# A change to a kernel

A Trainium2 kernel in Tile for eight cores. Each change is traced through the code before it is run; then its result is given, and at the end why.

## The inputs

From the reference program:

~~~python
kernel_name = 'mk_adj_resnorm_d2_adj_512_904aca'
~~~

The reference program's inputs, by name, type and shape, before any split over the cores:

~~~text
x: bfloat16 [128, 128, 512]
adj: bfloat16 [128, 128]
L0_gnn_Wq: bfloat16 [512, 512]
L0_gnn_bq: bfloat16 [512]
L0_gnn_Wk: bfloat16 [512, 512]
L0_gnn_bk: bfloat16 [512]
L0_gnn_Wv: bfloat16 [512, 512]
L0_gnn_bv: bfloat16 [512]
L0_gnn_Wo: bfloat16 [512, 512]
L0_gnn_bo: bfloat16 [512]
L1_gnn_Wq: bfloat16 [512, 512]
L1_gnn_bq: bfloat16 [512]
L1_gnn_Wk: bfloat16 [512, 512]
L1_gnn_bk: bfloat16 [512]
L1_gnn_Wv: bfloat16 [512, 512]
L1_gnn_bv: bfloat16 [512]
~~~

## The kernel

This version passes the check below.

~~~python
from contextlib import ExitStack
import concourse.bass as bass
from concourse import mybir
from concourse.libnrt import PhysicalAddress, get_dma_mask_from_physical, logical_to_physical_core_id
from concourse.masks import make_identity
AF = mybir.ActivationFunctionType
ALU = mybir.AluOpType
BF = mybir.dt.bfloat16
F32 = mybir.dt.float32
POOL = mybir.EngineType.Pool
SP = mybir.EngineType.SP
NB = 16
PHASES = [(0, 0, 2), (0, 2, 2), (1, 0, 2), (0, 4, 2), (1, 2, 2), (0, 6, 2), (1, 4, 2), (0, 8, 2), (1, 6, 2), (0, 10, 2), (1, 8, 2), (0, 12, 2), (1, 10, 2), (0, 14, 2), (1, 12, 2), (1, 14, 1), (1, 15, 1)]
COUNTS = {"pj": 2, "S": 2, "tp": 2, "U": 2, "xT": 5, "QT": 5, "KT": 5, "v": 14, "P": 4, "PM": 4, "O": 3, "OT": 2, "xc": 6, "y": 3, "st": 4}
LOOK = 1.5
GN = 256
PIECES = [(0, 2), (2, 2), (4, 2), (6, 2), (8, 2), (10, 2), (12, 2), (14, 1), (15, 1)]
NSB = 8
R_MIN, R_MAX = 1e-30, 1e30
LAT = 180
FW = 2
SELF = {"PE": 0, "ACT": 125, "DVE": 125, "POOL": 60}
def input_shard_spec():
    return {}
def rank0_of(arm):
    base = arm.logical - arm.logical % 8
    return logical_to_physical_core_id(base, arm.node_id_4)
class Op:
    __slots__ = ("eng", "durs", "dur", "fn", "deps", "acq", "rel", "prio", "start", "end", "ready", "seq")
class Planner:
    def __init__(self, pools):
        self.ops = []
        self.pools = pools
        self.slot_of = {}
        self.multi = {}
    def op(self, eng, dur, fn, deps=(), acq=(), rel=(), prio=0.0, ready=0.0):
        o = Op()
        o.durs = {eng: dur} if isinstance(eng, str) else dict(zip(eng, dur))
        o.eng = o.dur = None
        o.fn, o.deps, o.acq, o.rel, o.prio = fn, [d for d in deps if d], acq, rel, prio
        o.start = o.end = None
        o.ready = ready
        o.seq = len(self.ops)
        self.ops.append(o)
        return o
    def release_after(self, key, ops):
        self.multi[key] = list(ops)
    def plan(self):
        free = {p: [(0.0, i) for i in range(n)] for p, n in self.pools.items()}
        pool_of = {}
        eng_free = {}
        todo = {}
        for o in self.ops:
            for e in o.durs:
                todo.setdefault(e, []).append(o)
                eng_free[e] = 0.0
        for v in todo.values():
            v.sort(key=lambda o: (o.prio, o.seq))
        left = len(self.ops)
        def earliest(o, e):
            t = max(eng_free[e], o.ready)
            for d in o.deps:
                if d.end is None:
                    return None
                t = max(t, d.end + (SELF[e] if d.eng == e else LAT))
            need = {}
            for p, _ in o.acq:
                need[p] = need.get(p, 0) + 1
            for p, n in need.items():
                if len(free[p]) < n:
                    return None
                t = max(t, sorted(free[p])[n - 1][0])
            return t
        while left:
            best = None
            for e, lst in todo.items():
                cands = []
                for o in lst[:200]:
                    t = earliest(o, e)
                    if t is None:
                        continue
                    if len(o.durs) > 1:
                        other = min(max(t, eng_free[x]) + o.durs[x] for x in o.durs if x != e)
                        if other < t + o.durs[e]:
                            continue
                    cands.append((t, o))
                if not cands:
                    continue
                tmin = min(c[0] for c in cands)
                t, o = min((c for c in cands if c[0] <= tmin + 30), key=lambda c: (c[1].prio, c[1].seq))
                if best is None or t < best[0]:
                    best = (t, o, e)
            if best is None:
                raise RuntimeError("planner deadlock")
            t, o, e = best
            o.eng, o.dur = e, o.durs[e]
            o.start, o.end = t, t + o.dur
            eng_free[e] = o.end
            for p, k in o.acq:
                free[p].sort()
                _, n = free[p].pop(0)
                self.slot_of[k] = n
                pool_of[k] = p
            for k in o.rel:
                free[pool_of[k]].append((o.end + LAT, self.slot_of[k]))
            for k in [k for k, v in self.multi.items() if o in v]:
                if all(x.end is not None for x in self.multi[k]):
                    free[pool_of[k]].append((max(x.end for x in self.multi.pop(k)) + LAT, self.slot_of[k]))
            for x in o.durs:
                todo[x].remove(o)
            left -= 1
        return sorted(self.ops, key=lambda o: (o.start, o.seq))
def kernel(tc, ins, outs):
    nc = tc.nc
    out = outs[0]
    with ExitStack() as es:
        cpool = es.enter_context(tc.tile_pool(name="const", bufs=1))
        ppool = es.enter_context(tc.psum_pool(name="ps", bufs=1))
        recv = []
        for k, (i0, n) in enumerate(PIECES):
            if i0 < NB - NSB:
                recv.append(nc.dram_tensor(f"recv{k}", [7, 128, n, 512], BF)[:, :, :, :].rearrange("r p i d -> p r i d"))
            else:
                w = n * 512 + (FW if k == len(PIECES) - 1 else 0)
                recv.append(cpool.tile([128, 7, w], BF, name=f"recv{k}")[:])
        last = len(PIECES) - 1
        nc.gpsimd.memset(recv[last][:, :, 512:512 + FW], 1.0)
        cc = es.enter_context(tc.collective(replica_groups=[list(range(8))], shared_outs=recv, sems=len(PIECES)))
        def sb(name, shape, dt=BF):
            return cpool.tile(shape, dt, name=name)
        xs_all = sb("xs", [128, NB * 512 + FW])
        xs = xs_all[:, 0:NB * 512].rearrange("p (i d) -> p i d", d=512)
        okf = xs_all[:, NB * 512:NB * 512 + 1]
        last = len(PIECES) - 1
        rflag = recv[last][:, :, 512:513]
        nc.gpsimd.memset(xs_all[:, NB * 512:NB * 512 + FW], 1.0)
        x_in = ins["x"]
        pid = nc.sync.partition_id()
        W = {}
        for l in range(2):
            for n in ("Wq", "Wk", "Wv") + (("Wo",) if l == 0 else ()):
                W[l, n] = sb(f"w{l}{n}", [128, 4, 512])
        def load_w(l, n, eng):
            eng.dma_start(out=W[l, n][:], in_=ins[f"L{l}_gnn_{n}"][:, :].rearrange("(c p) n -> p c n", p=128))
        def load_x(i, n, eng):
            eng.dma_start(out=xs[:, i:i + n, :], in_=x_in[bass.ds(pid * NB + i, n)].rearrange("b p d -> p b d"))
        adj = sb("adj", [128, 128])
        bcol = sb("bcol", [128, 3, 4])
        bo_b = sb("bo_b", [128, 512])
        bv1_b = sb("bv1_b", [128, 512])
        wz = sb("wz", [128, 512])
        nc.vector.memset(wz[:], 0.0)
        def load_b(i, n):
            nc.sync.dma_start(out=bcol[:, i, :], in_=ins[n][:].rearrange("(c p) -> p c", p=128))
        for c in range(4):
            nc.scalar.dma_start(out=W[0, "Wv"][:, c, :], in_=ins["L0_gnn_Wv"][c * 128:(c + 1) * 128, :])
        load_x(0, 1, nc.sync)
        load_x(1, 1, nc.sync)
        load_x(2, 1, nc.sync)
        load_x(3, 1, nc.sync)
        load_b(0, "L0_gnn_bq")
        load_w(0, "Wq", nc.sync)
        load_w(0, "Wk", nc.scalar)
        nc.scalar.dma_start(out=adj[:], in_=ins["adj"][:, :])
        load_b(2, "L0_gnn_bv")
        load_w(0, "Wo", nc.sync)
        load_x(4, 4, nc.sync)
        nc.sync.dma_start(out=bo_b[:], in_=ins["L0_gnn_bo"][:].unsqueeze(0).broadcast_to([128, 512]))
        load_b(1, "L1_gnn_bq")
        nc.sync.dma_start(out=bv1_b[:], in_=ins["L1_gnn_bv"][:].unsqueeze(0).broadcast_to([128, 512]))
        for n in ("Wq", "Wk", "Wv"):
            load_w(1, n, nc.sync)
        load_x(8, 4, nc.sync)
        load_x(12, 4, nc.sync)
        nc.scalar.preload_act_table_set("natural_log_exp_and_others")
        ident = sb("ident", [128, 128])
        make_identity(nc, ident[:])
        bqs = sb("bqs", [128, 2, 4], F32)
        eps = sb("eps", [128, 1], F32)
        nc.gpsimd.memset(eps[:], 1e-5)
        RI = sb("RI", [128, 2 * NB, 8], F32)
        bvw = sb("bvw", [128, 4, 128])
        c0 = sb("c0", [128, 512])
        mk = [sb(f"mk{l}", [128, 128]) for l in range(2)]
        adjT = sb("adjT", [128, 128])
        SH = {
            "pj": lambda i: ppool.tile([128, 512], F32, name=f"pj{i}"),
            "S": lambda i: ppool.tile([128, 4, 128], F32, name=f"S{i}"),
            "tp": lambda i: ppool.tile([128, 4, 128], BF, name=f"tp{i}"),
            "U": lambda i: ppool.tile([128, 4, 65], F32, name=f"U{i}"),
            "xT": lambda i: sb(f"xT{i}", [128, 4, GN]),
            "QT": lambda i: sb(f"QT{i}", [128, 4, GN]),
            "KT": lambda i: sb(f"KT{i}", [128, 4, GN]),
            "v": lambda i: sb(f"v{i}", [128, 8, 65]),
            "P": lambda i: sb(f"P{i}", [128, 4, 128]),
            "PM": lambda i: sb(f"PM{i}", [128, 4, 128]),
            "O": lambda i: sb(f"O{i}", [128, 512]),
            "OT": lambda i: sb(f"OT{i}", [128, 4, 128]),
            "xc": lambda i: sb(f"xc{i}", [128, 512]),
            "y": lambda i: sb(f"y{i}", [128, 512]),
            "st": lambda i: sb(f"st{i}", [128, 12], F32),
        }
        tiles = {p: [mk_(i) for i in range(COUNTS[p])] for p, mk_ in SH.items()}
        for v in tiles["v"]:
            nc.gpsimd.memset(v[:, :, 64:65], 1.0)
        P = Planner(COUNTS)
        def T(*key):
            return tiles[key[0]][P.slot_of[key]]
        def evac(e, dst, src):
            if e == "ACT":
                nc.scalar.activation(dst, src, AF.Copy)
            else:
                nc.vector.tensor_copy(dst, src)
        def A(*key):
            return (key[0], key)
        def warm(n):
            t = T("pj", "warm")
            for _ in range(n):
                nc.tensor.matmul(t[:], lhsT=wz[:, 0:128], rhs=wz[:], start=True, stop=True)
        warm_op = P.op("PE", 2600, lambda: warm(6), acq=[A("pj", "warm")], prio=-9)
        P.op("PE", 900, lambda: warm(3), deps=[warm_op], rel=[("pj", "warm")], prio=-2.995)
        T_LOAD = {0: 2800, 1: 4500, 2: 4900, 3: 5300}
        for i in range(4, 16):
            T_LOAD[i] = 13000 if i < 8 else (20500 if i < 12 else 22000)
        T_W = {(0, "Wv"): 3700, (0, "Wq"): 7200, (0, "Wk"): 8800, (0, "Wo"): 11000, (1, "Wq"): 16000, (1, "Wk"): 17500, (1, "Wv"): 19000}
        def prep_dve():
            nc.vector.tensor_scalar_mul(bqs[:, 0, :], bcol[:, 0, :], 0.125)
        def prep_dve1():
            nc.vector.tensor_scalar_mul(bqs[:, 1, :], bcol[:, 1, :], 0.125)
        o_bqs = P.op("DVE", 100, prep_dve, prio=-2.5, ready=6000)
        P.op("DVE", 100, prep_dve1, prio=1, ready=16000)
        def prep_adj():
            t = T("tp", "adj")
            nc.tensor.transpose(t[:, 0, :], adj[:], ident[:])
        o_adjT = P.op("PE", 100, prep_adj, acq=[A("tp", "adj")], prio=-3, ready=9500)
        def prep_mask():
            t = T("tp", "adj")
            nc.vector.tensor_scalar(mk[0][:], t[:, 0, :], 1.0, None, ALU.is_equal)
            nc.vector.tensor_scalar(mk[1][:], t[:, 0, :], 0.0, None, ALU.not_equal)
        o_mask = P.op("DVE", 300, prep_mask, deps=[o_adjT], rel=[("tp", "adj")], prio=-5)
        def prep_bvw():
            nc.vector.tensor_copy(bvw[:], bcol[:, 2, :].unsqueeze(2).broadcast_to([128, 4, 128]))
        o_bvw = P.op("DVE", 400, prep_bvw, prio=0.1, ready=10000)
        def c0_pe():
            p = T("pj", "c0")
            for c in range(4):
                nc.tensor.matmul(p[:], lhsT=bvw[:, c, :], rhs=W[0, "Wo"][:, c, :], start=c == 0, stop=c == 3)
        o_c0p = P.op("PE", 1052, c0_pe, deps=[o_bvw], acq=[A("pj", "c0")], prio=0.2, ready=T_W[0, "Wo"])
        def c0_dve():
            nc.vector.tensor_tensor(c0[:], T("pj", "c0")[:], bo_b[:], ALU.add)
        o_c0 = P.op("DVE", 602, c0_dve, deps=[o_c0p], rel=[("pj", "c0")], prio=-5)
        x_ready = {}
        def plan_proj(ph, l, i0, n, base):
            N = n * 128
            xk, qk, kk = ("xT", ph), ("QT", ph), ("KT", ph)
            units = [("x", b) for b in range(n)]
            vs = [("v", b) for b in range(n)]
            if base is None:
                units += vs
            m = 4 // n
            for dc in range(0, 4, m):
                units += [("q", tuple(range(dc, dc + m))), ("k", tuple(range(dc, dc + m)))]
            if base is not None:
                units += vs
            ev = {}
            pes = []
            res = {"q": [], "k": [], "v": []}
            nu = len(units)
            for ui, (kind, a) in enumerate(units):
                pr = base + n * ui / nu if base is not None else -3 + 0.01 * ui
                if kind == "x":
                    tk = ("tp", "x", ph, a)
                    def f(a=a, tk=tk):
                        t = T(*tk)
                        for c in range(4):
                            nc.tensor.transpose(t[:, c, :], xs[:, i0 + a, c * 128:(c + 1) * 128], ident[:])
                    def g(eng, a=a, tk=tk):
                        evac(eng, T(*xk)[:, :, a * 128:(a + 1) * 128], T(*tk)[:])
                    o = P.op("PE", 270, f, deps=[x_ready.get(i0 + a)] if l == 1 else [warm_op], acq=[A(*tk)], prio=pr, ready=T_LOAD[i0 + a] if l == 0 else 0)
                    e = P.op(("DVE", "ACT"), (335, 480), g, deps=[o], acq=[A(*xk)] if a == 0 else [], rel=[tk], prio=pr - 1)
                    if a > 0:
                        e.deps.append(ev["x", 0])
                    ev["x", a] = e
                elif kind in "qk":
                    pk = ("pj", kind, ph, a)
                    w = W[l, "W" + kind]
                    def f(a=a, pk=pk, w=w):
                        p = T(*pk)
                        for dc in a:
                            d0 = (dc - a[0]) * N
                            for c in range(4):
                                nc.tensor.matmul(p[:, d0:d0 + N], lhsT=w[:, c, dc * 128:(dc + 1) * 128], rhs=T(*xk)[:, c, 0:N], start=c == 0, stop=c == 3)
                    o = P.op("PE", len(a) * 4 * N * 0.514, f, deps=[ev["x", b] for b in range(n)], acq=[A(*pk)], prio=pr, ready=T_W[l, "W" + kind])
                    pes.append(o)
                    key = qk if kind == "q" else kk
                    na = len(a)
                    def view(dst, na=na):
                        return dst.rearrange("p (a t) -> p a t", a=na)
                    engs, durs = ("ACT", "DVE"), (55 + na * N * 0.833, 70 + na * N * 1.04)
                    if kind == "q" and na == 1:
                        engs, durs = ("ACT", "DVE"), (145 + N * 0.833, 130 + N * 1.04)
                        def g(eng, a=a, pk=pk):
                            if eng == "ACT":
                                nc.scalar.activation(T(*qk)[:, a[0], 0:N], T(*pk)[:, 0:N], AF.Identity, bias=bqs[:, l, a[0]:a[0] + 1], scale=0.125)
                            else:
                                nc.vector.tensor_scalar(T(*qk)[:, a[0], 0:N], T(*pk)[:, 0:N], 0.125, bqs[:, l, a[0]:a[0] + 1], ALU.mult, ALU.add)
                    elif kind == "q":
                        engs, durs = ("DVE",), (70 + na * N * 1.04,)
                        def g(a=a, pk=pk, view=view):
                            nc.vector.scalar_tensor_tensor(T(*qk)[:, a[0]:a[-1] + 1, 0:N], view(T(*pk)[:]), 0.125, bqs[:, l, a[0]:a[-1] + 1].unsqueeze(2).broadcast_to([128, len(a), N]), ALU.mult, ALU.add)
                    else:
                        def g(eng, a=a, pk=pk, view=view):
                            evac(eng, T(*kk)[:, a[0]:a[-1] + 1, 0:N], view(T(*pk)[:, 0:len(a) * N]))
                    deps = [o] + ([o_bqs] if kind == "q" else [])
                    if res[kind]:
                        deps.append(res[kind][0])
                    e = P.op(engs, durs, g, deps=deps, acq=[A(*key)] if not res[kind] else [], rel=[pk], prio=pr - 1)
                    res[kind].append(e)
                else:
                    pk = ("pj", "v", ph, a)
                    vk = ("v", ph, a)
                    def f(a=a, pk=pk):
                        p = T(*pk)
                        for c in range(4):
                            nc.tensor.matmul(p[:], lhsT=T(*xk)[:, c, a * 128:(a + 1) * 128], rhs=W[l, "Wv"][:, c, :], start=c == 0, stop=c == 3)
                    def g(eng, a=a, pk=pk, vk=vk):
                        evac(eng, T(*vk)[:, :, 0:64], T(*pk)[:].rearrange("p (h d) -> p h d", h=8))
                    o = P.op("PE", 1052, f, deps=[ev["x", a]], acq=[A(*pk)], prio=pr, ready=T_W[l, "Wv"])
                    pes.append(o)
                    e = P.op(("ACT", "DVE"), (480, 605), g, deps=[o], acq=[A(*vk)], rel=[pk], prio=pr - 1)
                    res["v"].append(e)
            P.release_after(xk, pes)
            return res
        done_upto = [0]
        row_done = {}
        def plan_item(ph, l, i0, n, b, idx, pres):
            i = i0 + b
            it = (ph, b)
            last = b == n - 1
            ts = slice(b * 128, (b + 1) * 128)
            qk, kk, vk = ("QT", ph), ("KT", ph), ("v", ph, b)
            sk = [("S", it, t) for t in range(2)]
            def s_pe():
                for dc in range(4):
                    for t in range(2):
                        r = slice(t * 64, t * 64 + 64)
                        nc.tensor.matmul(T(*sk[t])[:, dc, :], lhsT=T(*kk)[r, dc, ts], rhs=T(*qk)[r, dc, ts], start=True, stop=True)
            o_s = P.op("PE", 375, s_pe, deps=pres["q"] + pres["k"], acq=[A(*k) for k in sk], rel=[qk, kk] if last else [], prio=idx)
            xck = ("xc", it)
            add = c0 if l == 0 else bv1_b
            def xc_pool():
                nc.gpsimd.tensor_tensor(T(*xck)[:], xs[:, i, :], add[:], ALU.add)
            o_xc = P.op("POOL", 1110, xc_pool, deps=[o_c0] if l == 0 else [x_ready[i]], acq=[A(*xck)], prio=idx, ready=T_LOAD[i])
            ok = ("O", it)
            norms = []
            for t in range(2):
                pk, mkk, uk = ("P", it, t), ("PM", it, t), ("U", it, t)
                def ex(t=t, pk=pk):
                    nc.scalar.activation(T(*pk)[:], T(*sk[t])[:], AF.Exp)
                o_e = P.op("ACT", 490, ex, deps=[o_s], acq=[A(*pk)], rel=[sk[t]], prio=idx)
                def mm(t=t, pk=pk, mkk=mkk):
                    nc.vector.tensor_tensor(T(*mkk)[:], T(*pk)[:], mk[l][:].unsqueeze(1).broadcast_to([128, 4, 128]), ALU.mult)
                o_m = P.op("DVE", 340, mm, deps=[o_e, o_mask], acq=[A(*mkk)], rel=[pk], prio=idx)
                def av(t=t, mkk=mkk, uk=uk):
                    U = T(*uk)
                    for j in range(4):
                        nc.tensor.matmul(U[:, j, :], lhsT=T(*mkk)[:, j, :], rhs=T(*vk)[:, 2 * j + t, :], start=True, stop=True)
                o_av = P.op("PE", 133, av, deps=[o_m, pres["v"][b]], acq=[A(*uk)], rel=[mkk] + ([vk] if t == 1 else []), prio=idx - 2)
                def rec(t=t, uk=uk):
                    nc.vector.reciprocal(RI[:, l * NB + i, t * 4:t * 4 + 4], T(*uk)[:, :, 64])
                o_rec = P.op("DVE", 90, rec, deps=[o_av], prio=idx - 1)
                rec_ops.setdefault((l, i), []).append(o_rec)
                def nrm(t=t, uk=uk):
                    U = T(*uk)
                    ri = RI[:, l * NB + i, t * 4:t * 4 + 4]
                    Ov = T(*ok)[:].rearrange("p (j t d) -> p t j d", t=2, d=64)
                    nc.vector.tensor_tensor(Ov[:, t], U[:, :, 0:64], ri.unsqueeze(2).broadcast_to([128, 4, 64]), ALU.mult)
                norms.append(P.op("DVE", 335, nrm, deps=[o_rec] + ([] if t == 0 else [norms[0]]), acq=[A(*ok)] if t == 0 else [], rel=[uk], prio=idx - 1))
            yk, stk = ("y", it), ("st", it)
            if l == 0:
                tk, otk, wk = ("tp", "o", it), ("OT", it), ("pj", "o", it)
                def ot():
                    t = T(*tk)
                    for c in range(4):
                        nc.tensor.transpose(t[:, c, :], T(*ok)[:, c * 128:(c + 1) * 128], ident[:])
                o_ot = P.op("PE", 270, ot, deps=norms, acq=[A(*tk)], rel=[ok], prio=idx - 2)
                def ote(eng):
                    evac(eng, T(*otk)[:], T(*tk)[:])
                o_ote = P.op(("DVE", "ACT"), (335, 480), ote, deps=[o_ot], acq=[A(*otk)], rel=[tk], prio=idx - 1)
                def wo():
                    p = T(*wk)
                    for c in range(4):
                        nc.tensor.matmul(p[:], lhsT=T(*otk)[:, c, :], rhs=W[0, "Wo"][:, c, :], start=c == 0, stop=c == 3)
                o_wo = P.op("PE", 1052, wo, deps=[o_ote], acq=[A(*wk)], rel=[otk], prio=idx - 2, ready=T_W[0, "Wo"])
                def yy():
                    nc.vector.tensor_tensor(T(*yk)[:], T(*wk)[:], T(*xck)[:], ALU.add)
                o_y = P.op("DVE", 602, yy, deps=[o_wo, o_xc], acq=[A(*yk)], rel=[wk, xck], prio=idx - 1)
            else:
                def yy():
                    nc.vector.tensor_tensor(T(*yk)[:], T(*ok)[:], T(*xck)[:], ALU.add)
                o_y = P.op("DVE", 340, yy, deps=norms + [o_xc], acq=[A(*yk)], rel=[ok, xck], prio=idx - 1)
            def bn():
                nc.vector.bn_stats(T(*stk)[:, 0:6], T(*yk)[:])
            o_bn = P.op("DVE", 602, bn, deps=[o_y], acq=[A(*stk)], prio=idx - 1)
            def bna():
                nc.vector.bn_aggr(T(*stk)[:, 6:8], T(*stk)[:, 0:6])
            o_bn = P.op("DVE", 75, bna, deps=[o_bn], prio=idx - 1)
            def rstd():
                st = T(*stk)
                nc.scalar.activation(st[:, 8:9], st[:, 7:8], AF.Ln, bias=eps[:])
                nc.scalar.activation(st[:, 9:10], st[:, 8:9], AF.Exp, scale=-0.5)
            o_r = P.op("ACT", 520, rstd, deps=[o_bn], prio=idx - 2)
            def ln():
                st = T(*stk)
                nc.vector.tensor_scalar(xs[:, i, :], T(*yk)[:], st[:, 6:7], st[:, 9:10], ALU.subtract, ALU.mult)
            o_ln = P.op("DVE", 330, ln, deps=[o_r], rel=[yk, stk], prio=idx - 1)
            if l == 0:
                x_ready[i] = o_ln
            else:
                row_done[i] = o_ln
        def store_own(i0, n):
            nc.sync.dma_start(out=out[i0:i0 + n].rearrange("b p d -> p b d"), in_=xs[:, i0:i0 + n, :])
        def rank0_take(k, incs):
            i0, n = PIECES[k]
            cc.wait_inc(cc.sems[k], incs, acquire=[recv[k]])
            for j in range(n):
                src = recv[k][:, :, j, :] if i0 < NB - NSB else recv[k][:, :, j * 512:(j + 1) * 512]
                nc.sync.dma_start(out=out.rearrange("(r i) p d -> i p r d", r=8)[i0 + j][:, 1:8, :], in_=src)
        def exchange(k):
            i0, n = PIECES[k]
            store_own(i0, n)
            for arm in tc.SwitchCoreId([POOL, SP]):
                rank = arm.logical % 8
                d = rank0_of(arm)
                dpa = PhysicalAddress.from_phys(d, node_id=arm.node_id_4)
                if rank == 0:
                    base = arm.logical - arm.logical % 8
                    incs = sum(bin(get_dma_mask_from_physical(logical_to_physical_core_id(base + r, arm.node_id_4), d)).count("1") for r in range(1, 8))
                    if k == 0:
                        cc.wait_entry_barrier(synchronizes=recv)
                    rank0_take(k, incs)
                else:
                    src = xs[:, i0:i0 + n, :] if i0 < NB - NSB else xs_all[:, i0 * 512:(i0 + n) * 512 + (FW if k == last else 0)]
                    cc.remote_dma(
                        recv[k][:, rank - 1], src,
                        remote_sem=cc.sems[k], pid=dpa.pnc, routing_id=dpa.rid,
                        dma_engine_mask=get_dma_mask_from_physical(arm.pa.phys, d))
        scr = [sb(f"scr{j}", [128, 2 * NB, 8], F32) for j in range(2)]
        okc = sb("okc", [128, 4], F32)
        rec_ops = {}
        def check(dst, l, i0, n):
            v = RI[:, l * NB + i0:l * NB + i0 + n, :]
            a_, b_ = scr[0][:, 0:n, :], scr[1][:, 0:n, :]
            nc.vector.tensor_scalar(a_, v, R_MIN, None, ALU.is_ge)
            nc.vector.scalar_tensor_tensor(b_, v, R_MAX, a_, ALU.is_le, ALU.mult)
            nc.vector.tensor_reduce(dst, b_, mybir.AxisListType.XY, ALU.min)
        def check_adj():
            a_, b_ = scr[0][:, 0:16, :], scr[1][:, 0:16, :]
            v = adj[:].rearrange("p (a b) -> p a b", b=8)
            nc.vector.tensor_scalar(a_, v, 0.0, None, ALU.is_equal)
            nc.vector.scalar_tensor_tensor(b_, v, 1.0, a_, ALU.is_equal, ALU.add)
            nc.vector.tensor_reduce(okc[:, 3:4], b_, mybir.AxisListType.XY, ALU.min)
        def check_last():
            check(okc[:, 2:3], 1, NB - 1, 1)
            nc.vector.tensor_reduce(okf, okc[:], mybir.AxisListType.X, ALU.min)
        idx = 0
        starts = []
        for (l, i0, n) in PHASES:
            starts.append(idx)
            idx += n
        pk = 0
        pend = plan_proj(0, *PHASES[0], None)
        for ph, (l, i0, n) in enumerate(PHASES):
            for b in range(n):
                plan_item(ph, l, i0, n, b, starts[ph] + b, pend)
                if l == 1 and i0 + b == NB - 1:
                    allrec = [o for (ll, ii), v in rec_ops.items() if (ll, ii) != (1, NB - 1) for o in v]
                    o1 = P.op("DVE", 700, lambda: check(okc[:, 0:1], 0, 0, NB), deps=[o for (ll, ii), v in rec_ops.items() if ll == 0 for o in v], prio=starts[ph] - 3)
                    o2 = P.op("DVE", 700, lambda: check(okc[:, 1:2], 1, 0, NB - 1), deps=allrec, prio=starts[ph] - 3)
                    o3 = P.op("DVE", 500, check_adj, prio=6, ready=12000)
                    o_okf = P.op("DVE", 400, check_last, deps=rec_ops[1, NB - 1] + [o1, o2, o3], prio=starts[ph] - 0.5)
                if l == 1:
                    while pk < len(PIECES) and PIECES[pk][0] + PIECES[pk][1] <= i0 + b + 1:
                        j0, m = PIECES[pk]
                        P.op("POOL", 800, lambda k=pk: exchange(k), deps=[row_done[j] for j in range(j0, j0 + m)] + ([o_okf] if pk == last else []), prio=starts[ph] + b)
                        pk += 1
            if ph + 1 < len(PHASES):
                l2, j0, n2 = PHASES[ph + 1]
                pend = plan_proj(ph + 1, l2, j0, n2, starts[ph] + LOOK)
        order = P.plan()
        f = 0
        for i0_, n_ in PIECES:
            f = max(f, max(row_done[j].end for j in range(i0_, i0_ + n_)) + 900 + 600 * n_ + 5100) + (2550 if i0_ >= NB - NSB else 3500) * n_
        print("COMM", round(f + 1500))
        print("ROWS", [round(row_done[i].end / 1000, 1) for i in range(NB)])
        for e in ("PE", "ACT", "DVE", "POOL"):
            v = [o for o in order if o.eng == e]
            print("PLAN", e, "busy", round(sum(o.dur for o in v)), "end", round(max(o.end for o in v)))
        E = mybir.EngineType
        with tc.manual_schedule(engines={E.PE, E.Activation, E.DVE, E.Pool}):
            for o in order:
                if len(o.durs) > 1:
                    o.fn(o.eng)
                else:
                    o.fn()
        onesf = sb("onesf", [128, 1])
        nc.vector.memset(onesf[:], 1.0)
        fps = tiles["U"][0]
        nc.tensor.matmul(fps[0:1, 0, 0:7], lhsT=onesf[:], rhs=recv[last][:, :, 512], start=True, stop=True)
        nc.tensor.matmul(fps[0:1, 0, 7:8], lhsT=onesf[:], rhs=okf, start=True, stop=True)
        fmin = sb("fmin", [1, 2], F32)
        nc.vector.tensor_reduce(fmin[:, 0:1], fps[0:1, 0, 0:8], mybir.AxisListType.X, ALU.min)
        fint = sb("fint", [1, 1], mybir.dt.int32)
        nc.vector.tensor_scalar(fint[:], fmin[:, 0:1], 127.5, None, ALU.is_lt)
        bad = nc.values_load(fint[0:1, 0:1], min_val=0, max_val=1)
        with tc.If(bad > 0):
            fallback(tc, nc, ins, out, sb, tiles, W, ident, adj, bqs, c0, bv1_b, eps)
def fallback(tc, nc, ins, out, sb, tiles, W, ident, adj, bqs, c0, bv1_b, eps):
    masks = [sb(f"fm{l}", [128, 128]) for l in range(2)]
    nc.vector.tensor_scalar(masks[0][:], adj[:], -1.0, 1e9, ALU.add, ALU.mult)
    nc.vector.tensor_scalar(masks[1][:], adj[:], 0.0, -1e9, ALU.is_equal, ALU.mult)
    xb = sb("f_xb", [128, 512])
    xT, QT, KT = (tiles[k][0][:, :, 0:128] for k in ("xT", "QT", "KT"))
    v = tiles["v"][0]
    PT = sb("f_PT", [128, 8, 128])
    Pm = sb("f_P", [128, 2, 4, 128])
    Sm = sb("f_Sm", [128, 4, 128], F32)
    nm = sb("f_nm", [128, 2, 4], F32)
    O, xc, y, OT, st = (tiles[k][0] for k in ("O", "xc", "y", "OT", "st"))
    pj, tp = tiles["pj"][0], tiles["tp"][0]
    ri = sb("f_ri", [128, 2, 4], F32)
    def transpose4(dst, src):
        for c in range(4):
            nc.tensor.transpose(tp[:, c, :], src(c), ident[:])
        nc.vector.tensor_copy(dst, tp[:])
    with tc.For_i(0, 8 * NB) as ib:
        nc.sync.dma_start(out=xb[:], in_=ins["x"][bass.ds(ib, 1)].rearrange("b p d -> p (b d)"))
        for l in range(2):
            transpose4(xT, lambda c: xb[:, c * 128:(c + 1) * 128])
            for wn, dst in (("Wq", QT), ("Wk", KT)):
                for dc in range(4):
                    for c in range(4):
                        nc.tensor.matmul(pj[:, dc * 128:(dc + 1) * 128], lhsT=W[l, wn][:, c, dc * 128:(dc + 1) * 128], rhs=xT[:, c, :], start=c == 0, stop=c == 3)
                for dc in range(4):
                    if wn == "Wq":
                        nc.scalar.activation(dst[:, dc, :], pj[:, dc * 128:(dc + 1) * 128], AF.Identity, bias=bqs[:, l, dc:dc + 1], scale=0.125)
                    else:
                        nc.scalar.activation(dst[:, dc, :], pj[:, dc * 128:(dc + 1) * 128], AF.Copy)
            for c in range(4):
                nc.tensor.matmul(pj[:], lhsT=xT[:, c, :], rhs=W[l, "Wv"][:, c, :], start=c == 0, stop=c == 3)
            nc.scalar.activation(v[:, :, 0:64], pj[:].rearrange("p (h d) -> p h d", h=8), AF.Copy)
            for t in range(2):
                S = tiles["S"][t]
                for dc in range(4):
                    r = slice(t * 64, t * 64 + 64)
                    nc.tensor.matmul(S[:, dc, :], lhsT=QT[r, dc, :], rhs=KT[r, dc, :], start=True, stop=True)
                for j in range(4):
                    nc.vector.tensor_tensor_reduce(out=Sm[:, j, :], in0=S[:, j, :], in1=masks[l][:], scale=-1.0, scalar=3.0e38, op0=ALU.add, op1=ALU.min, accum_out=nm[:, t, j:j + 1])
                    nc.scalar.activation(Pm[:, t, j, :], Sm[:, j, :], AF.Exp, bias=nm[:, t, j:j + 1], scale=-1.0)
                transpose4(PT[:, t * 4:t * 4 + 4, :], lambda c, t=t: Pm[:, t, c, :])
                U = tiles["U"][t]
                for j in range(4):
                    nc.tensor.matmul(U[:, j, :], lhsT=PT[:, t * 4 + j, :], rhs=v[:, 2 * j + t, :], start=True, stop=True)
                nc.vector.reciprocal(ri[:, t, :], U[:, :, 64])
                Ov = O[:].rearrange("p (j t d) -> p t j d", t=2, d=64)
                nc.vector.tensor_tensor(Ov[:, t], U[:, :, 0:64], ri[:, t, :].unsqueeze(2).broadcast_to([128, 4, 64]), ALU.mult)
            nc.vector.tensor_tensor(xc[:], xb[:], (c0 if l == 0 else bv1_b)[:], ALU.add)
            if l == 0:
                transpose4(OT[:], lambda c: O[:, c * 128:(c + 1) * 128])
                for c in range(4):
                    nc.tensor.matmul(pj[:], lhsT=OT[:, c, :], rhs=W[0, "Wo"][:, c, :], start=c == 0, stop=c == 3)
                nc.vector.tensor_tensor(y[:], pj[:], xc[:], ALU.add)
            else:
                nc.vector.tensor_tensor(y[:], O[:], xc[:], ALU.add)
            nc.vector.bn_stats(st[:, 0:6], y[:])
            nc.vector.bn_aggr(st[:, 6:8], st[:, 0:6])
            nc.scalar.activation(st[:, 8:9], st[:, 7:8], AF.Ln, bias=eps[:])
            nc.scalar.activation(st[:, 9:10], st[:, 8:9], AF.Exp, scale=-0.5)
            nc.vector.tensor_scalar(xb[:], y[:], st[:, 6:7], st[:, 9:10], ALU.subtract, ALU.mult)
        nc.sync.dma_start(out=out[bass.ds(ib, 1)].rearrange("b p d -> p (b d)"), in_=xb[:])
~~~

## The check

Each version is built for the chip and then run in the instruction-level simulator with its race detector on. The run must end, and the outputs must be finite and agree with the reference within bounds. A version can fail by a data race, a semaphore race, a deadlock, NaN or inf, wrong values, a read of memory that it has not written, or a refusal by the build. The simulator fills memory that was never written with NaN and refuses most reads of bytes that still belong to an earlier tile. Tile gives a tile its slot at its first write; tiles of one tag take their slots in the order in which the code first writes them, while other ready work may be reordered; a deadlock over slots is found when the kernel is built.

## Change 1, to the kernel above

~~~diff
--- before.py
+++ after.py
@@ -11,10 +11,11 @@
 SP = mybir.EngineType.SP
 NB = 16
 PHASES = [(0, 0, 2), (0, 2, 2), (1, 0, 2), (0, 4, 2), (1, 2, 2), (0, 6, 2), (1, 4, 2), (0, 8, 2), (1, 6, 2), (0, 10, 2), (1, 8, 2), (0, 12, 2), (1, 10, 2), (0, 14, 2), (1, 12, 2), (1, 14, 1), (1, 15, 1)]
-COUNTS = {"pj": 2, "S": 2, "tp": 2, "U": 2, "xT": 5, "QT": 5, "KT": 5, "v": 14, "P": 4, "PM": 4, "O": 3, "OT": 2, "xc": 6, "y": 3, "st": 4}
+COUNTS = {"pj": 2, "S": 2, "tp": 2, "U": 2, "xT": 3, "QT": 5, "KT": 5, "v": 12, "P": 4, "PM": 4, "O": 3, "OT": 2, "xc": 6, "y": 3, "st": 4}
 LOOK = 1.5
 GN = 256
-PIECES = [(0, 2), (2, 2), (4, 2), (6, 2), (8, 2), (10, 2), (12, 2), (14, 1), (15, 1)]
+PIECES = [(0, 2), (2, 2), (4, 2), (6, 2), (8, 2), (10, 2), (12, 1), (13, 1), (14, 1), (15, 1)]
+T_OPEN = 36000
 NSB = 8
 R_MIN, R_MAX = 1e-30, 1e30
 LAT = 180
@@ -125,7 +126,8 @@
                 recv.append(cpool.tile([128, 7, w], BF, name=f"recv{k}")[:])
         last = len(PIECES) - 1
         nc.gpsimd.memset(recv[last][:, :, 512:512 + FW], 1.0)
-        cc = es.enter_context(tc.collective(replica_groups=[list(range(8))], shared_outs=recv, sems=len(PIECES)))
+        open_cc = lambda: es.enter_context(tc.collective(replica_groups=[list(range(8))], shared_outs=recv, sems=len(PIECES)))
+        cc_box = []
         def sb(name, shape, dt=BF):
             return cpool.tile(shape, dt, name=name)
         xs_all = sb("xs", [128, NB * 512 + FW])
@@ -152,24 +154,28 @@
         nc.vector.memset(wz[:], 0.0)
         def load_b(i, n):
             nc.sync.dma_start(out=bcol[:, i, :], in_=ins[n][:].rearrange("(c p) -> p c", p=128))
+        xT0 = sb("xT0", [128, 4, NB * 128])
+        def load_xT(i, n):
+            nc.sync.dma_start_transpose(xT0[:, :, i * 128:(i + n) * 128], x_in[bass.ds(pid * NB + i, n)].rearrange("b p d -> (b p) d"))
         for c in range(4):
             nc.scalar.dma_start(out=W[0, "Wv"][:, c, :], in_=ins["L0_gnn_Wv"][c * 128:(c + 1) * 128, :])
-        load_x(0, 1, nc.sync)
-        load_x(1, 1, nc.sync)
-        load_x(2, 1, nc.sync)
-        load_x(3, 1, nc.sync)
-        load_b(0, "L0_gnn_bq")
-        load_w(0, "Wq", nc.sync)
-        load_w(0, "Wk", nc.scalar)
-        nc.scalar.dma_start(out=adj[:], in_=ins["adj"][:, :])
-        load_b(2, "L0_gnn_bv")
+        load_xT(0, 2)
+        load_w(0, "Wq", nc.scalar)
+        load_w(0, "Wk", nc.sync)
+        for i, n in enumerate(["L0_gnn_bq", "L1_gnn_bq", "L0_gnn_bv"]):
+            nc.gpsimd.dma_start(out=bcol[:, i, :], in_=ins[n][:].rearrange("(c p) -> p c", p=128))
+        nc.gpsimd.dma_start(out=adj[:], in_=ins["adj"][:, :])
+        load_xT(2, 2)
+        nc.gpsimd.dma_start(out=bo_b[:], in_=ins["L0_gnn_bo"][:].unsqueeze(0).broadcast_to([128, 512]))
         load_w(0, "Wo", nc.sync)
+        load_x(0, 4, nc.sync)
+        load_xT(4, 4)
         load_x(4, 4, nc.sync)
-        nc.sync.dma_start(out=bo_b[:], in_=ins["L0_gnn_bo"][:].unsqueeze(0).broadcast_to([128, 512]))
-        load_b(1, "L1_gnn_bq")
-        nc.sync.dma_start(out=bv1_b[:], in_=ins["L1_gnn_bv"][:].unsqueeze(0).broadcast_to([128, 512]))
+        nc.gpsimd.dma_start(out=bv1_b[:], in_=ins["L1_gnn_bv"][:].unsqueeze(0).broadcast_to([128, 512]))
         for n in ("Wq", "Wk", "Wv"):
             load_w(1, n, nc.sync)
+        load_xT(8, 4)
+        load_xT(12, 4)
         load_x(8, 4, nc.sync)
         load_x(12, 4, nc.sync)
         nc.scalar.preload_act_table_set("natural_log_exp_and_others")
@@ -217,12 +223,10 @@
             t = T("pj", "warm")
             for _ in range(n):
                 nc.tensor.matmul(t[:], lhsT=wz[:, 0:128], rhs=wz[:], start=True, stop=True)
-        warm_op = P.op("PE", 2600, lambda: warm(6), acq=[A("pj", "warm")], prio=-9)
-        P.op("PE", 900, lambda: warm(3), deps=[warm_op], rel=[("pj", "warm")], prio=-2.995)
-        T_LOAD = {0: 2800, 1: 4500, 2: 4900, 3: 5300}
-        for i in range(4, 16):
-            T_LOAD[i] = 13000 if i < 8 else (20500 if i < 12 else 22000)
-        T_W = {(0, "Wv"): 3700, (0, "Wq"): 7200, (0, "Wk"): 8800, (0, "Wo"): 11000, (1, "Wq"): 16000, (1, "Wk"): 17500, (1, "Wv"): 19000}
+        warm_op = P.op("PE", 3400, lambda: warm(8), acq=[A("pj", "warm")], rel=[("pj", "warm")], prio=-9)
+        T_XT = [3500] * 2 + [9500] * 2 + [13500] * 4 + [22000] * 4 + [24000] * 4
+        T_LOAD = [12500] * 4 + [16000] * 4 + [26000] * 4 + [28000] * 4
+        T_W = {(0, "Wv"): 3500, (0, "Wq"): 5500, (0, "Wk"): 7000, (0, "Wo"): 11000, (1, "Wq"): 17500, (1, "Wk"): 19000, (1, "Wv"): 20500}
         def prep_dve():
             nc.vector.tensor_scalar_mul(bqs[:, 0, :], bcol[:, 0, :], 0.125)
         def prep_dve1():
@@ -253,7 +257,9 @@
         def plan_proj(ph, l, i0, n, base):
             N = n * 128
             xk, qk, kk = ("xT", ph), ("QT", ph), ("KT", ph)
-            units = [("x", b) for b in range(n)]
+            units = [("x", b) for b in range(n)] if l else []
+            def XT():
+                return T(*xk) if l else xT0[:, :, i0 * 128:(i0 + n) * 128]
             vs = [("v", b) for b in range(n)]
             if base is None:
                 units += vs
@@ -276,7 +282,7 @@
                             nc.tensor.transpose(t[:, c, :], xs[:, i0 + a, c * 128:(c + 1) * 128], ident[:])
                     def g(eng, a=a, tk=tk):
                         evac(eng, T(*xk)[:, :, a * 128:(a + 1) * 128], T(*tk)[:])
-                    o = P.op("PE", 270, f, deps=[x_ready.get(i0 + a)] if l == 1 else [warm_op], acq=[A(*tk)], prio=pr, ready=T_LOAD[i0 + a] if l == 0 else 0)
+                    o = P.op("PE", 270, f, deps=[x_ready[i0 + a]], acq=[A(*tk)], prio=pr)
                     e = P.op(("DVE", "ACT"), (335, 480), g, deps=[o], acq=[A(*xk)] if a == 0 else [], rel=[tk], prio=pr - 1)
                     if a > 0:
                         e.deps.append(ev["x", 0])
@@ -289,8 +295,8 @@
                         for dc in a:
                             d0 = (dc - a[0]) * N
                             for c in range(4):
-                                nc.tensor.matmul(p[:, d0:d0 + N], lhsT=w[:, c, dc * 128:(dc + 1) * 128], rhs=T(*xk)[:, c, 0:N], start=c == 0, stop=c == 3)
-                    o = P.op("PE", len(a) * 4 * N * 0.514, f, deps=[ev["x", b] for b in range(n)], acq=[A(*pk)], prio=pr, ready=T_W[l, "W" + kind])
+                                nc.tensor.matmul(p[:, d0:d0 + N], lhsT=w[:, c, dc * 128:(dc + 1) * 128], rhs=XT()[:, c, 0:N], start=c == 0, stop=c == 3)
+                    o = P.op("PE", len(a) * 4 * N * 0.514, f, deps=[ev.get(("x", b)) for b in range(n)], acq=[A(*pk)], prio=pr, ready=max(T_W[l, "W" + kind], T_XT[i0 + n - 1] if l == 0 else 0))
                     pes.append(o)
                     key = qk if kind == "q" else kk
                     na = len(a)
@@ -322,14 +328,15 @@
                     def f(a=a, pk=pk):
                         p = T(*pk)
                         for c in range(4):
-                            nc.tensor.matmul(p[:], lhsT=T(*xk)[:, c, a * 128:(a + 1) * 128], rhs=W[l, "Wv"][:, c, :], start=c == 0, stop=c == 3)
+                            nc.tensor.matmul(p[:], lhsT=XT()[:, c, a * 128:(a + 1) * 128], rhs=W[l, "Wv"][:, c, :], start=c == 0, stop=c == 3)
                     def g(eng, a=a, pk=pk, vk=vk):
                         evac(eng, T(*vk)[:, :, 0:64], T(*pk)[:].rearrange("p (h d) -> p h d", h=8))
-                    o = P.op("PE", 1052, f, deps=[ev["x", a]], acq=[A(*pk)], prio=pr, ready=T_W[l, "Wv"])
+                    o = P.op("PE", 1052, f, deps=[ev.get(("x", a))], acq=[A(*pk)], prio=pr, ready=max(T_W[l, "Wv"], T_XT[i0 + n - 1] if l == 0 else 0))
                     pes.append(o)
                     e = P.op(("ACT", "DVE"), (480, 605), g, deps=[o], acq=[A(*vk)], rel=[pk], prio=pr - 1)
                     res["v"].append(e)
-            P.release_after(xk, pes)
+            if l:
+                P.release_after(xk, pes)
             return res
         done_upto = [0]
         row_done = {}
@@ -421,12 +428,14 @@
         def store_own(i0, n):
             nc.sync.dma_start(out=out[i0:i0 + n].rearrange("b p d -> p b d"), in_=xs[:, i0:i0 + n, :])
         def rank0_take(k, incs):
+            cc = cc_box[0]
             i0, n = PIECES[k]
             cc.wait_inc(cc.sems[k], incs, acquire=[recv[k]])
             for j in range(n):
                 src = recv[k][:, :, j, :] if i0 < NB - NSB else recv[k][:, :, j * 512:(j + 1) * 512]
                 nc.sync.dma_start(out=out.rearrange("(r i) p d -> i p r d", r=8)[i0 + j][:, 1:8, :], in_=src)
         def exchange(k):
+            cc = cc_box[0]
             i0, n = PIECES[k]
             store_own(i0, n)
             for arm in tc.SwitchCoreId([POOL, SP]):
@@ -487,6 +496,7 @@
             if ph + 1 < len(PHASES):
                 l2, j0, n2 = PHASES[ph + 1]
                 pend = plan_proj(ph + 1, l2, j0, n2, starts[ph] + LOOK)
+        P.op("POOL", 200, lambda: cc_box.append(open_cc()), prio=-9, ready=T_OPEN)
         order = P.plan()
         f = 0
         for i0_, n_ in PIECES:
@@ -497,12 +507,14 @@
             v = [o for o in order if o.eng == e]
             print("PLAN", e, "busy", round(sum(o.dur for o in v)), "end", round(max(o.end for o in v)))
         E = mybir.EngineType
-        with tc.manual_schedule(engines={E.PE, E.Activation, E.DVE, E.Pool}):
-            for o in order:
-                if len(o.durs) > 1:
-                    o.fn(o.eng)
-                else:
-                    o.fn()
+        region = tc.manual_schedule(engines={E.PE, E.Activation, E.DVE, E.Pool})
+        region.__enter__()
+        for o in order:
+            if len(o.durs) > 1:
+                o.fn(o.eng)
+            else:
+                o.fn()
+        region.__exit__(None, None, None)
         onesf = sb("onesf", [128, 1])
         nc.vector.memset(onesf[:], 1.0)
         fps = tiles["U"][0]
@@ -514,16 +526,14 @@
         nc.vector.tensor_scalar(fint[:], fmin[:, 0:1], 127.5, None, ALU.is_lt)
         bad = nc.values_load(fint[0:1, 0:1], min_val=0, max_val=1)
         with tc.If(bad > 0):
-            fallback(tc, nc, ins, out, sb, tiles, W, ident, adj, bqs, c0, bv1_b, eps)
-def fallback(tc, nc, ins, out, sb, tiles, W, ident, adj, bqs, c0, bv1_b, eps):
-    masks = [sb(f"fm{l}", [128, 128]) for l in range(2)]
+            fallback(tc, nc, ins, out, sb, tiles, W, ident, adj, bqs, c0, bv1_b, eps, mk)
+def fallback(tc, nc, ins, out, sb, tiles, W, ident, adj, bqs, c0, bv1_b, eps, mk):
+    masks = mk
     nc.vector.tensor_scalar(masks[0][:], adj[:], -1.0, 1e9, ALU.add, ALU.mult)
     nc.vector.tensor_scalar(masks[1][:], adj[:], 0.0, -1e9, ALU.is_equal, ALU.mult)
-    xb = sb("f_xb", [128, 512])
+    xb = tiles["y"][1]
     xT, QT, KT = (tiles[k][0][:, :, 0:128] for k in ("xT", "QT", "KT"))
     v = tiles["v"][0]
-    PT = sb("f_PT", [128, 8, 128])
-    Pm = sb("f_P", [128, 2, 4, 128])
     Sm = sb("f_Sm", [128, 4, 128], F32)
     nm = sb("f_nm", [128, 2, 4], F32)
     O, xc, y, OT, st = (tiles[k][0] for k in ("O", "xc", "y", "OT", "st"))
@@ -556,11 +566,11 @@
                     nc.tensor.matmul(S[:, dc, :], lhsT=QT[r, dc, :], rhs=KT[r, dc, :], start=True, stop=True)
                 for j in range(4):
                     nc.vector.tensor_tensor_reduce(out=Sm[:, j, :], in0=S[:, j, :], in1=masks[l][:], scale=-1.0, scalar=3.0e38, op0=ALU.add, op1=ALU.min, accum_out=nm[:, t, j:j + 1])
-                    nc.scalar.activation(Pm[:, t, j, :], Sm[:, j, :], AF.Exp, bias=nm[:, t, j:j + 1], scale=-1.0)
-                transpose4(PT[:, t * 4:t * 4 + 4, :], lambda c, t=t: Pm[:, t, c, :])
+                    nc.scalar.activation(tiles["P"][t][:, j, :], Sm[:, j, :], AF.Exp, bias=nm[:, t, j:j + 1], scale=-1.0)
+                transpose4(tiles["PM"][t][:], lambda c, t=t: tiles["P"][t][:, c, :])
                 U = tiles["U"][t]
                 for j in range(4):
-                    nc.tensor.matmul(U[:, j, :], lhsT=PT[:, t * 4 + j, :], rhs=v[:, 2 * j + t, :], start=True, stop=True)
+                    nc.tensor.matmul(U[:, j, :], lhsT=tiles["PM"][t][:, j, :], rhs=v[:, 2 * j + t, :], start=True, stop=True)
                 nc.vector.reciprocal(ri[:, t, :], U[:, :, 64])
                 Ov = O[:].rearrange("p (j t d) -> p t j d", t=2, d=64)
                 nc.vector.tensor_tensor(Ov[:, t], U[:, :, 0:64], ri[:, t, :].unsqueeze(2).broadcast_to([128, 4, 64]), ALU.mult)
~~~

### Trace

1. Hunks, in order.
   - `COUNTS` cuts xT from 5 to 3 and v from 14 to 12. `PIECES` goes from 9 to 10, with (12,2) split, and `T_OPEN = 36000` is new.
   - `tc.collective` moves from the top into a lambda. `cc_box` holds the result.
   - `xT0` [128,4,2048] bf16 is new, filled by `start_transpose` DMAs on sync. The order of loads changes, and the biases and adj move to the gpsimd queue.
   - There is one warm op. `T_XT`, `T_LOAD` and `T_W` are new estimates.
   - `plan_proj` has no "x" units for layer 0. `XT()` picks the operand, and `release_after` runs for layer 1 only.
   - `rank0_take` and `exchange` read `cc_box[0]`. A POOL op opens the collective.
   - The `with` of the schedule region becomes explicit enter and exit.
   - The fallback reuses mk, y[1], P and PM.

2. Pieces. Rows 0..15 are covered once: four pairs for rows 0-7, then (8,2), (10,2) and four singles. `i0 < NB - NSB` sends k=0..3 to DRAM and k=4..9 to SBUF. `last` is 9 in both places, so the flag columns sit at 512:514 of recv[9], as `rflag` and the final matmul read. `sems=len(PIECES)` gives 10 semaphores, one per k. Piece (12,1) is queued once item 12 is planned, where `12+1 <= i0+b+1` with i0=12, b=0; `row_done[12]` exists then.

3. Space, in KiB per partition: recv 56, xs 16, seven weights 28, xT 6, QT and KT 20, v about 12.2, P and PM 8, O 3, OT 2, xc 6, y 3, xT0 16, scr 2, Sm 2, and about 8 for the small ones. That is near 188, against the roughly 208 that the Trainium skill's SBUF page leaves on trn2. It fits by a wide margin.

4. Transposes. Do the layouts agree? The matmul wants `xT0[p, c, t] = x[t, c*128+p]`, since the weight chunk is `(c p) n -> p c n`. The source is [n*128, 512] and the destination [128, 4, n*128], so chunk c of the 512 columns falls in dim 1. Each column range i*128:(i+n)*128 is written once, by calls (0,2), (2,2), (4,4), (8,4), (12,4), which make 16. The input already went by HWDGE into bf16 tiles without a cast, so elements are two bytes. The DMA page of the Trainium skill asks for HWDGE, an SBUF destination, 2-byte elements and a partition multiple of 16: 256 or 512 rows on sync satisfy it. How the call splits 512 columns into 3-D output is not printed.

5. Does a second transposing stream run? All five are issued on sync, so there is one stream. The remote writes are the other danger that page names: a transpose beside remote writes can hang. Tile serializes transposes against remote-DMA sends. The open op is planned at 36000, after the planned 24000 of the last transpose. How the collective's entry handles arriving writes is in an unseen body, and the lines for that were not changed other than in place.

6. Layer 0 readers. `XT()` for l=0 slices `xT0[:, :, i0*128:(i0+n)*128]`; for phase 1 that is columns 256:512. The v matmul takes `c, a*128:(a+1)*128`, the Q/K matmul `0:N` with N=256. Both are full [128,...] operands. `ev.get(("x", b))` is None and `Op.deps` filters it. The real wait on the DMA is Tile's tracking of xT0; `ready` is an estimate only. The residual still reads `xs[:, i, :]`, which `load_x` (0,4), (4,4), (8,4), (12,4) all fill, and `ln` overwrites it only after the `xc` read through `o_y`.

7. Slots. xT is now taken only by layer 1: three slots, with one phase of look-ahead. Each is released after all `pes` of its phase. For v, 12 slots hold six phases of two rows. QT and KT are unchanged. The planner takes the slot at op time, and the emitted order follows planned starts, so a slot's reuse is emitted after its last reader.

8. Bias order. The loop writes bcol 0, 1, 2 from L0 bq, L1 bq, L0 bv. `prep_dve` reads 0, `prep_dve1` reads 1 and `prep_bvw` reads 2. They match. All writers precede the region in program text, so real dependencies hold.

9. The open op. `exchange` does `cc = cc_box[0]`, but carries no planner dependency on the open op. Can exchange(0) be emitted first? That would be an IndexError while building. It needs row_done[0] and row_done[1] in layer 1. Wk waits for 7000, Wo for 11000, x for 12500; c0 ends near 13500, so xc for rows 0 and 1 ends near 15000 and 16000. Layer-0 rows end near 18000-19000. Phase 2 then needs two transposes and 6.3 us of projections on PE, sharing it with phase 1 items (about 2 us each), which ends near 29000. S, exp, mask, AV and the norm-to-ln chain add 4 to 6 us per row.

10. VectorE bounds it too. After about 13700 it owes the tails of two rows (3 us), phase 1 (about 9 us) and phase 2 (about 7.5 us), plus evacuations for phase 3. The sum gives roughly 34000 to 38000 for row 1. The exchange then has a further 180 of `LAT`, and prio 5 against -9: in a tie within 30 ns the open op wins. The margin is thin and cannot be computed exactly by hand. A constant placed just under the first exchange fits these numbers.

11. Context order. The collective enters on the `es` stack inside the region, and the region exits first; the collective closes at the stack's end, after the fallback `If`, as its lifetime ended before. Whether the builder lets a collective open inside the region is not printed. Memset of recv[9] is still written earlier in the text.

12. Fallback. masks write mk, which nothing reads afterwards outside it. `xb` is y[1] and `y` is y[0], distinct. P[t] and PM[t] are [128,4,128] bf16, the shape that `transpose4` copies from tp. Tile orders these against earlier users.

13. Weighing. No data fault follows from the printed lines. The riskiest new access is xT0's DMA-written data read by the layer 0 matmuls, closed by Tile's tracking of that one tile. The chief residual risk is step 9's order of open and exchange(0), or a builder check on the transpose or on the late open. A pass is the likelier forecast.

Verdict before the run: it passes the check (chance of passing: 64 in 100).

### Result

The version deadlocked.

~~~text
concourse.bass_interp.DeadlockException: Deadlock detected!
Tile xT0_173 (needed by I-483, InstTensorCopy from kernel.py::219) is waiting for a slot of tag 'xT0' (without tag= or offset=, a tile's tag is its name) of pool 'const' (bufs=1); all of that tag's slots are held by xT0_124.
If the tiles on a line above must be live at the same time, raise bufs= for their tag or give some of them another tag.
Core 0, ins I-486, InstTensorTensor from kernel.py::384 deadlocked waiting for instruction I-483, InstTensorCopy from kernel.py::219 to start in instruction I-486
Core 0, ins I-487, InstTensorTensor from kernel.py::369 deadlocked waiting for instruction I-486, InstTensorTensor from kernel.py::384 to start in instruction I-487
Core 0, ins I-488, InstMatmult from kernel.py::331 deadlocked waiting for instruction I-483, InstTensorCopy from kernel.py::219 to complete in instruction I-488
Core 0, ins I-489, InstMatmult from kernel.py::331 deadlocked waiting for instruction I-483, InstTensorCopy from kernel.py::219 to complete in instruction I-489
Core 0, ins I-489, InstMatmult from kernel.py::331 deadlocked waiting for instruction I-488, InstMatmult from kernel.py::331 to start in instruction I-489
Core 0, ins I-490, InstMatmult from kernel.py::331 deadlocked waiting for instruction I-489, InstMatmult from kernel.py::331 to start in instruction I-490
Core 0, ins I-492, InstTensorScalarPtr from kernel.py::422 deadlocked waiting for instruction I-487, InstTensorTe
~~~

## Trying a fix

The message says that `xT0_173`, needed by I-483 (line 219, `evac`'s `tensor_copy`), waits for the one slot of tag 'xT0' in 'const', held by `xT0_124`. Two allocations bear that name: the new `xT0 = sb("xT0", ...)` and the layer-1 buffer `sb(f"xT{i}", ...)` at i = 0. `sb` sets no tag, so both share one slot. Phase 2's evacuation first writes the second, while layer-0 projections of later phases still read the first. The region keeps them behind that copy: I-486 (384) and I-487 (369) queue after I-483, and the matmuls I-488 and I-489 (331) wait for it. The message is cut at I-492. Both tiles live together, so they need different names. Renaming the new one leaves the pool table alone; no other printed name repeats.

~~~diff
--- before.py
+++ after.py
@@ -155,5 +155,5 @@
         def load_b(i, n):
             nc.sync.dma_start(out=bcol[:, i, :], in_=ins[n][:].rearrange("(c p) -> p c", p=128))
-        xT0 = sb("xT0", [128, 4, NB * 128])
+        xT0 = sb("xin_T", [128, 4, NB * 128])
         def load_xT(i, n):
             nc.sync.dma_start_transpose(xT0[:, :, i * 128:(i + n) * 128], x_in[bass.ds(pid * NB + i, n)].rearrange("b p d -> (b p) d"))
~~~

With its own name the DMA-filled tile keeps its slot to its last reader, and the layer-1 buffer gets a separate one, so I-483 has no slot to wait for. The cost is 2 KiB per partition, near 188 in all against roughly 208. The open op most likely already precedes the first exchange, as emission raised no IndexError. What the deadlock may have hidden is the transposing DMA's layout and the late-opened collective. Chance of passing: 82 in 100.

The patched version passed the check.

The run confirms that the shared name was the only fault the check found here: both tiles now have storage, and no IndexError arose, so the open op is emitted before the first `exchange`. The rename cures the fault, adds no order and gives up no part of the change, at 2 KiB more per partition. It does not show whether the fallback ran, and the patched version was not run on a chip. The matmuls I-488 and I-489 come from the V projection's line and wait for the copy to complete, so they are most likely phase 2's own, reading what it writes. The later layer-0 projections stand behind them in the planned PE order.

## Why change 1 failed

In a pool, a tile made without `tag=` or `offset=` is tagged by its name, so with `bufs=1` for that tag two tiles of one name take turns in one slot. The second gets it at its first write, after the last use of the first. The rule is in the message. It builds only if no use of the first is ordered behind that write. Before the change only the pool table's tile carried the name, so nothing had to take turns.

On a chip. The build stops while the instructions are being ordered, so no program exists and nothing reaches a chip.

The trace in hindsight. No step compared the new tile's name with the existing ones. Step 3 counted "xT 6" and "xT0 16" as separate storage, and step 7 said "xT is now taken only by layer 1: three slots". Both assumed distinct slots, while the first of the three shared its tag with the input buffer.

Expanding `sb(f"xT{i}", ...)` at i=0 shows the match, and `PHASES` shows the overlap in use: `(1, 0, 2)` stands third, while layer 0 runs on to `(0, 14, 2)`. Step 13 named xT0's DMA-written data as the riskiest access and closed it by dependency tracking, which orders accesses but gives no second slot.

Step 9's doubt about the open op did not decide the result: the patched version keeps `T_OPEN` and passes.

To carry over. When a change adds a tile to a pool, find its tag, which is its name where neither `tag=` nor `offset=` is given, expand every formatted name in that pool and look for an equal one. If more tiles share a tag than `bufs=` gives slots, as two do here, check whether more of them must be live at once than there are slots.
